# A change to a kernel

A Trainium2 kernel in Tile. Each change is traced through the code before it is run; then its result is given, and at the end why.

## The kernel

This version passes the check below. Lines that stand in the diff are not repeated here, as marked.

~~~python
import math
from collections import deque
from contextlib import ExitStack
import concourse.bass as bass
import concourse.tile as tile
from concourse import mybir
from concourse.masks import make_identity
from concourse._compat import with_exitstack
F32 = mybir.dt.float32
F32R = mybir.dt.float32r
I32 = mybir.dt.int32
AF = mybir.ActivationFunctionType
ALU = mybir.AluOpType
AX = mybir.AxisListType
PSUM = bass.MemoryType.PSUM
DRAM = bass.MemoryType.DRAM
P = 128
EPS = 1e-6
N_HEADS = 16
NB = 512
def raw(ap):
    return ap.bitcast(F32)
class InOrder:
    def __init__(self, tc, engine):
        self.tc, self.engine, self.before = tc, engine, None
    def __getattr__(self, name):
        call = getattr(self.engine, name)
        def ordered(*args, **kwargs):
            made = call(*args, **kwargs)
            ins = getattr(made, "ins", made)
            if self.before is not None:
                self.tc.add_manual_dep(
                    ins,
                    self.before,
                    mybir.DependencyInfo(mybir.DependencyClass.NoSync, mybir.DependencyReason.DATA),
                    reason="order",
                )
            self.before = ins.name
            return made
        return ordered
class Filler:
    def __init__(self):
        self.items, self.pieces, self.loaded = deque(), deque(), False
    def add(self, item):
        self.items.append(item)
    def left(self):
        return len(self.pieces) + sum(len(pieces) for _, pieces in self.items)
    def step(self):
        if not self.pieces:
            if not self.items:
                return
            load, pieces = self.items.popleft()
            if not self.loaded:
                load()
            self.pieces.extend(pieces)
            self.loaded = bool(self.items)
            if self.items:
                self.items[0][0]()
        self.pieces.popleft()()
@with_exitstack
def tile_cond_transformer_block(
    ctx: ExitStack,
    tc: tile.TileContext,
    x: bass.AP,
    cond_t: bass.AP,
    mod_w: bass.AP,
    mod_b: bass.AP,
    qk_w: bass.AP,
    vo_w: bass.AP,
    ffn_w: bass.AP,
    out: bass.AP,
):
    nc = tc.nc
    pe = InOrder(tc, nc.tensor)
    dve = InOrder(tc, nc.vector)
    act = InOrder(tc, nc.scalar)
    B, L, D = x.shape
    NF = ffn_w.shape[0]
    C = D // P
    DH = D // N_HEADS
    HG = P // DH
    T = L // P
    NH = L // NB
    TB = NB // P
    NT = B * T
    NBLK = NT // TB
    SCALE = 1.0 / math.sqrt(DH)
    KROWS = 3 * DH
    const = ctx.enter_context(tc.tile_pool(name="const", bufs=1))
    dram = ctx.enter_context(tc.tile_pool(name="dram", bufs=1, space=DRAM))
    keep = ctx.enter_context(tc.tile_pool(name="keep", bufs=2))
    ps = ctx.enter_context(tc.tile_pool(name="ps", bufs=2, space=PSUM))
    ident = const.tile([P, P], F32, tag="ident", name="ident")
    make_identity(nc, ident)
    ones = const.tile([P, DH], F32, tag="ones", name="ones")
    dve.memset(ones, 1.0)
    ssq1 = const.tile([P, NT], F32, tag="ssq1", name="ssq1")
    inv1 = const.tile([P, NT], F32, tag="inv1", name="inv1")
    def dram_tile(shape, name: str):
        return dram.tile(shape, F32, tag=name, name=name)
    x1_d = [dram_tile([P, D], f"x1d{t}") for t in range(NT)]
    ffn_d = [dram_tile([P, 2, 3 * D], f"ffnd{f}") for f in range(NF)]
# ... lines 103 to 120 stand in the diff
        dve.tensor_tensor(lo, src, raw(hi), ALU.subtract)
    def inverse_rms(r, ssq, name: str):
        n = ssq.shape[1]
        v, w = (const.tile([P, NT], F32, tag=f"rs{k}", name=f"{name}_{k}")[:, :n] for k in range(2))
        dve.tensor_scalar(v, ssq, 1.0 / D, EPS, ALU.mult, ALU.add)
        half = w.bitcast(I32)
        dve.tensor_scalar(half, v.bitcast(I32), 1, None, ALU.logical_shift_right)
        dve.tensor_scalar(r.bitcast(I32), half, -1.0, float(0x5F3759DF), ALU.mult, ALU.add)
        for _ in range(4):
            dve.tensor_tensor(w, r, r, ALU.mult)
            dve.tensor_tensor(w, w, v, ALU.mult)
            dve.tensor_scalar(w, w, -0.5, 1.5, ALU.mult, ALU.add)
            dve.tensor_tensor(r, r, w, ALU.mult)
    def condition(sb, norm: int, b: int, name: str):
        gb = sb.tile([P, 2, D], F32, tag="gb", name=f"gb{name}", bufs=1)
        nc.sync.dma_start(
            out=gb.rearrange("p s d -> p (s d)"),
            in_=mod_d[norm][b : b + 1].rearrange("o s d -> o (s d)").to_broadcast([P, 2 * D]),
        )
        return gb
# ... lines 141 to 156 stand in the diff
        fill.step()
    phase = ExitStack()
    phase_ps = ExitStack()
    early = ExitStack()
    sb = phase.enter_context(tc.tile_pool(name="sb", bufs=2))
    pj = early.enter_context(tc.tile_pool(name="pj", bufs=2, side="right"))
    ps_st = phase_ps.enter_context(tc.tile_pool(name="ps_st", bufs=2, space=PSUM))
    ps_s = phase_ps.enter_context(tc.tile_pool(name="ps_s", bufs=3, space=PSUM))
    ps_av = phase_ps.enter_context(tc.tile_pool(name="ps_av", bufs=1, space=PSUM))
    EB = 3
    kst = [sb.tile([P, HG, L], F32R, tag=f"kst{i}", name=f"kst{i}", bufs=1) for i in range(2)]
    for k in kst:
        nc.gpsimd.memset(raw(k[KROWS : KROWS + 1]), 1.0)
    qk_d, o_d, v_d = {}, {}, {}
    for b in range(B):
        for h in range(NH):
            o_d[b, h] = dram_tile([P, C, 2, NB], f"od{b}_{h}")
            for hg in range(C):
                for which in range(2):
                    qk_d[b, hg, which, h] = dram_tile([2, DH, HG, NB], f"qkd{b}_{hg}_{which}_{h}")
        v_d[b] = dram_tile([P, T, D], f"vd{b}")
    wqk_d = {(i, hg): dram_tile([P, 2 * D], f"wqkd{i}_{hg}") for i in range(2) for hg in range(C)}
    made = set()
    stored = set()
    got = {}
    yT, gbs = {}, {}
    def item_norm(b: int, h: int):
        xt = []
        t0 = b * T + h * TB
        def load():
            for i in range(TB):
                xt.append(pj.tile([P, D], F32, tag="xt", name=f"xt{t0 + i}", bufs=TB))
                nc.sync.dma_start(out=xt[i], in_=x_rows(x, t0 + i))
            if h == 0 and b:
                gbs[b] = condition(pj, 0, b, f"1_{b}")
# ... lines 192 to 198 stand in the diff
            prepare(0)
            prepare(1)
        def prepare(i: int):
            scaled(xt[i], inv1[:, t0 + i : t0 + i + 1], gbs[b])
        def one(i: int):
# ... lines 204 to 210 stand in the diff
        def load():
            name = f"{b}_{hg}_{which}"
            wt.append(pj.tile([P, 2, C, P], F32R, tag="wqk", name=f"wqk{name}", bufs=2))
            flat = wt[0].rearrange("p s c m -> p (s c m)")
            if (which, hg) in made:
# ... lines 216 to 233 stand in the diff
                dve.scalar_tensor_tensor(e[:, 1], pp[h], scale, raw(e[:, 0]), ALU.mult, ALU.subtract)
                for j in range(HG):
                    nc.sync.dma_start(
                        out=qk_d[b, hg, which, h][:, :, j, :].rearrange("s p n -> p s n"),
                        in_=raw(e[j * DH : (j + 1) * DH]),
# ... lines 239 to 273 stand in the diff
            nc.sync.dma_start(
# ... lines 275 to 302 stand in the diff
            inverse_rms(inv1[:, T:], ssq1[:, T:], "ir1")
    units = [(b, hg, h) for b in range(B) for hg in range(C) for h in range(NH)]
    NU = len(units)
    qst, vt = {}, {}
    def load_k(b: int, hg: int):
        assert (b, hg, 1) in stored
        k = kst[(b * C + hg) % 2]
        for h in range(NH):
            cols = slice(h * NB, (h + 1) * NB)
            src = qk_d[b, hg, 1, h].rearrange("s p j n -> (s p) j n")
            nc.sync.dma_start(out=raw(k[0:DH, :, cols]), in_=src[0:DH])
            nc.sync.dma_start(out=raw(k[DH:KROWS, :, cols]), in_=src)
    def load_v(b: int, hg: int):
        assert (b, "v") in stored
        vt[b, hg] = sb.tile([P, T, P], F32, tag="vt", name=f"vt{b}_{hg}")
        nc.sync.dma_start(out=vt[b, hg], in_=v_d[b][:, :, hg * P : (hg + 1) * P])
    def load_q(u: int):
        b, hg, h = units[u]
        q = sb.tile([P, HG, NB], F32R, tag="qst", name=f"qst{u}", bufs=3)
        assert (b, hg, 0) in stored
        src = qk_d[b, hg, 0, h].rearrange("s p j n -> (s p) j n")
        nc.sync.dma_start(out=raw(q[0 : 2 * DH]), in_=src)
        nc.sync.dma_start(out=raw(q[2 * DH : KROWS]), in_=src[0:DH])
        qst[u] = q
    nmax = {}
    NM = HG * TB * NH
    LEAD = 2 * HG
    def max_pass(n: int):
        u, n = divmod(n, NM)
        if u >= NU:
            return
        b, hg, _ = units[u]
        if n == 0:
            nmax[u] = sb.tile([P, 2, HG * TB], F32, tag="nmax", name=f"nmax{u}")
        half, j, qt = n % NH, n // NH // TB, n // NH % TB
        s = ps_s.tile([P, NB], F32, tag="s", name=f"s{u}_{n}")
        pe.matmul(
            s,
            qst[u][0:KROWS, j, qt * P : (qt + 1) * P],
            kst[(b * C + hg) % 2][0:KROWS, j, half * NB : (half + 1) * NB],
            start=True,
            stop=True,
        )
        dve.tensor_reduce(nmax[u][:, half, n // NH : n // NH + 1], s, AX.X, ALU.max, negate=True)
        if n == NM - 1:
            nm = sb.tile([P, HG * TB], F32, tag="nm", name=f"nm{u}")
# ... lines 349 to 355 stand in the diff
        rm = dram_tile([1, HG * NB], f"rm{u}")
        nc.sync.dma_start(out=rm.rearrange("o (p n) -> (o p) n", n=P), in_=raw(row))
        nc.sync.dma_start(out=raw(qst[u][KROWS : KROWS + 1]).rearrange("o j n -> o (j n)"), in_=rm)
    probs, accs, avs, recs = {}, {}, {}, {}
# ... lines 360 to 366 stand in the diff
            kst[(b * C + hg) % 2][0 : KROWS + 1, j, k * P : (k + 1) * P],
            qst[u][0 : KROWS + 1, j, :],
            start=True,
# ... lines 370 to 382 stand in the diff
            avs[u] = ps_av.tile([P, NB], F32, tag="av", name=f"av{u}")
        for j in range(HG):
            pe.matmul(
                avs[u][j * DH : (j + 1) * DH],
                vt[b, hg][:, k, j * DH : (j + 1) * DH],
                probs[u, k][:, j],
                start=(k == 0),
# ... lines 390 to 400 stand in the diff
        act.copy(sums, pp)
        few = sb.tile([P, NB // DH], F32, tag="few", name=f"few{u}")
        sd = dram_tile([HG, NB], f"sd{u}")
        for j in range(HG):
            nc.sync.dma_start(out=sd[j : j + 1], in_=sums[j * DH : j * DH + 1])
        nc.sync.dma_start(out=few, in_=sd.rearrange("j (p f) -> (j p) f", p=DH))
        recs[u] = few
    def normalize_inverse(u: int):
        few = recs[u]
# ... lines 410 to 416 stand in the diff
                in_=rd[j * DH : (j + 1) * DH].rearrange("(o p) f -> o (p f)", o=1).to_broadcast([DH, NB]),
# ... lines 418 to 433 stand in the diff
        fh[f] = pools["early" if f < 2 else "late"].tile([P, 3, D], F32R, tag=f"fh{f}", name=f"fh{f}", bufs=1)
        nc.sync.dma_start(out=raw(fh[f]).rearrange("p a d -> p (a d)"), in_=ffn_d[f][:, 0])
    def load_lo(n: int, f: int):
        lo = pools["early"].tile([P, 2, D], F32R, tag="gl", name=f"gl{n}_{f}")
        nc.sync.dma_start(out=raw(lo).rearrange("p a d -> p (a d)"), in_=ffn_d[f][:, 1, : 2 * D])
        lo2 = pools["early"].tile([P, D], F32R, tag="ol", name=f"ol{n}_{f}")
        nc.sync.dma_start(out=raw(lo2), in_=ffn_d[f][:, 1, 2 * D :])
        flo[n, f] = lo, lo2
    def item_norm2(n: int):
        xt, got2 = [], {}
        t0 = n * TB
        def load():
# ... lines 446 to 451 stand in the diff
            pool = pools["early"]
            ssq = pool.tile([P, TB], F32, tag="ssq", name=f"ssq2_{n}")
            got2["inv"] = pool.tile([P, TB], F32, tag="inv", name=f"inv2_{n}")
            for i in range(TB):
                scr = pool.tile([P, D], F32, tag="scr", name=f"sq2_{t0 + i}", bufs=1)
                act.activation(scr, xt[i], AF.Square, accum_out=ssq[:, i : i + 1])
            inverse_rms(got2["inv"], ssq, f"ir2_{n}")
            where = pools["late" if n % 2 else "early"]
            y2T[n] = where.tile([P, 2, C, NB], F32R, tag="y2T", name=f"y2T{n}", bufs=1)
            prepare(0)
            prepare(1)
        def prepare(i: int):
            scaled(xt[i], got2["inv"][:, i : i + 1], got2["gb"])
        def one(i: int):
# ... lines 466 to 472 stand in the diff
        def load():
            for i in range(TB):
                t = n * TB + i
                x1t.append(pools["early"].tile([P, D], F32, tag="x1", name=f"xb{t}", bufs=TB))
                nc.sync.dma_start(out=x1t[i], in_=x1_d[t])
                twice[t] = pools["late"].tile([P, D], F32, tag="xr", name=f"xr{t}", bufs=TB)
                nc.sync.dma_start(out=twice[t], in_=x_rows(x, t))
        def add():
            for i in range(TB):
                r = twice[n * TB + i]
                nc.gpsimd.tensor_tensor(r, r, x1t[i], ALU.add)
# ... lines 484 to 489 stand in the diff
            pp = ps_h.tile([P, NB], F32, tag="h", name=f"ph{n}_{f}_{a}")
            for c in range(C):
                cols = slice(c * P, (c + 1) * P)
                three(pp, fh[f][:, a, cols], lo[:, a, cols], y[:, 0, c], y[:, 1, c], c == 0, c == C - 1)
            parts.append(pp)
        gate, hid = parts
        act.activation(h, gate, AF.Sigmoid)
        dve.tensor_tensor(h, gate, h, ALU.mult)
        dve.tensor_tensor(h, hid, h, ALU.mult)
        act.copy(e[:, 0], h)
        nc.gpsimd.tensor_tensor(e[:, 1], h, raw(e[:, 0]), ALU.subtract)
        return e
    def accumulate(n: int, f: int, e):
        if f == 0:
            acc[n] = [ps_acc.tile([P, D], F32, tag=f"acc{i}", name=f"acc{n}_{i}") for i in range(TB)]
        lo = flo[n, f][1]
        for i in range(TB):
            cols = slice(i * P, (i + 1) * P)
            three(acc[n][i], e[:, 0, cols], e[:, 1, cols], fh[f][:, 2], lo, f == 0, f == NF - 1)
            if f == NF - 1:
                t = n * TB + i
                res = twice.pop(t)
                dve.tensor_tensor(res, acc[n][i], res, ALU.add)
                nc.sync.dma_start(out=x_rows(out, t), in_=res)
    def item_switch():
        def switch():
            early.close()
            pools["early"] = ctx.enter_context(
                tc.tile_pool(name="early", bufs=2, side="right", reuse_waits="tile")
            )
            for f in range(2):
# ... lines 521 to 540 stand in the diff
        cols = slice(2 * n, 2 * n + 2)
        flat = slice(2 * n * D, (2 * n + 2) * D)
        nc.scalar.dma_start(out=modw[:, cols].rearrange("p s d -> p (s d)"), in_=mod_w[:, flat])
        nc.scalar.dma_start(
            out=modb[:, cols].rearrange("p s d -> p (s d)"), in_=mod_b[:, flat].to_broadcast([P, 2 * D])
        )
    cond0 = const.tile([P, P], F32, tag="cond0", name="cond0")
# ... lines 548 to 580 stand in the diff
        if n == 0:
            for _ in range(2 * C):
                fill_step()
                done += 1
        max_pass(n)
        while done < 2 * C + (n + 1) * (todo - 2 * C - 8) // NM:
            fill_step()
            done += 1
    load_q(1)
    max_rows(0)
    load_v(0, 0)
    while done < todo:
# ... lines 593 to 605 stand in the diff
            fill.add(item_out(b, t))
# ... lines 607 to 613 stand in the diff
        nxt = divmod(b * C + hg + 1, C)
        for k in range(T):
            step = u * T + k
            due = -(-(step + 1) * total // (NU * T))
            for j in range(HG):
# ... lines 619 to 634 stand in the diff
                        weighted(u - 1, T - 1)
                elif spent < due:
                    fill.step()
# ... lines 638 to 669 stand in the diff
    accumulate(0, 1, e1)
    phase.close()
    pools["late"] = late = ctx.enter_context(tc.tile_pool(name="late", bufs=2, reuse_waits="tile"))
    before = None
    for t in range(T):
        fill.add(item_out(B - 1, t))
    for n in range(NBLK):
        if n + 1 < NBLK:
            fill.add(item_norm2(n + 1))
        fill.add(item_residual(n))
        start = 2 if n == 0 else 0
        for f in range(start, NF):
            if n == 0:
                load_hi(f)
            load_lo(n, f)
            e = hidden_in(late, "h", "he", n, f)
            if before is not None:
                accumulate(*before)
            before = (n, f, e)
            tick()
            for _ in range(-(-fill.left() // max(NF - 2 - f, 1))):
                fill_step()
    accumulate(*before)
def kernel(**inputs):
    import numpy as np
    import concourse.bacc as bacc
    from concourse.bass_utils import run_bass_kernel_spmd
    given = {k.removeprefix("L0_cond_"): np.asarray(a) for k, a in inputs.items()}
    x = given["x"]
    D = x.shape[2]
    C = D // P
    NF = given["gate_w"].shape[0] // P
    norms = ("g1", "b1", "g2", "b2")
    def blocks(w, n):
        return w.reshape(n, P, C, P).transpose(0, 3, 2, 1).reshape(n, P, D)
    arrays = {
        "x": x,
        "cond_t": given["cond_256"].T,
        "mod_w": np.concatenate([given[f"{n}w"].T for n in norms], axis=1),
        "mod_b": np.concatenate([given[f"{n}b"] for n in norms])[None],
        "qk_w": np.stack([blocks(given[w], C) for w in ("Wq", "Wk")]),
        "vo_w": np.stack([given[w].T.reshape(C, P, D) for w in ("Wv", "Wo")]),
        "ffn_w": np.concatenate(
            [
                blocks(given["gate_w"], NF),
                blocks(given["hid_w"], NF),
                given["out_w"].reshape(D, NF, P).transpose(1, 2, 0),
            ],
            axis=2,
        ),
    }
    arrays = {f"in_{k}": np.ascontiguousarray(a) for k, a in arrays.items()}
    nc = bacc.Bacc("TRN2", target_bir_lowering=False, num_devices=1)
    args = [
        nc.dram_tensor(k, a.shape, mybir.dt.from_np(a.dtype), kind="ExternalInput").ap() for k, a in arrays.items()
    ]
    args.append(nc.dram_tensor("out", x.shape, F32, kind="ExternalOutput").ap())
    with tile.TileContext(nc, schedule_with_timeline_sim=True) as tc:
        tile_cond_transformer_block(tc, *args)
    return run_bass_kernel_spmd(nc, [arrays], core_ids=[0]).results[0]["out"]
~~~

## The check

Each version is built for the chip and then run in the instruction-level simulator with its race detector on. The run must end, and the outputs must be finite and agree with the reference within bounds. A version can fail by a data race, a semaphore race, a deadlock, NaN or inf, wrong values, a read of memory that it has not written, or a refusal by the build. The simulator fills memory that was never written with NaN and refuses most reads of bytes that still belong to an earlier tile. Tile gives a tile its slot at its first write; tiles of one tag take their slots in the order in which the code first writes them, while other ready work may be reordered; a deadlock over slots is found when the kernel is built.

## Change 1, to the kernel above

~~~diff
--- before.py
+++ after.py
@@ -103,18 +103,29 @@
     mod_d = [dram_tile([B, 2, D], f"modd{n}") for n in range(2)]
     def x_rows(ap: bass.AP, t: int):
         return ap[t // T, (t % T) * P : (t % T + 1) * P, :]
-    waiting = []
-    def later(call, slots: int = 1):
-        waiting.append([slots, call])
+    urgent, lazy, count = [], [], {}
+    def later(call, tiles, slow: bool = False):
+        (lazy if slow else urgent).append((call, {id(t): t for t in tiles}))
+    def run(queue, w):
+        queue.remove(w)
+        w[0]()
+    def fresh(pool, shape, dtype, tag: str, name: str, bufs: int):
+        tiles = count.setdefault(tag, [])
+        if len(tiles) >= bufs:
+            for queue in (urgent, lazy):
+                for w in [w for w in queue if id(tiles[-bufs]) in w[1]]:
+                    run(queue, w)
+        tiles.append(pool.tile(shape, dtype, tag=tag, name=name, bufs=bufs))
+        return tiles[-1]
+    def bank(name: str, shape=(P, NB)):
+        return fresh(ps, list(shape), F32, "w", name, 2)
     def tick():
-        for w in waiting:
-            w[0] -= 1
-        due = [w for w in waiting if w[0] <= 0]
-        waiting[:] = [w for w in waiting if w[0] > 0]
-        for _, call in due:
-            call()
-    def flush():
-        while waiting:
+        for queue in (urgent, lazy):
+            if queue:
+                run(queue, queue[0])
+                return
+    def flush(until=lambda: False):
+        while (urgent or lazy) and not until():
             tick()
     def split(hi, lo, src):
         act.copy(hi, src)
@@ -141,16 +152,22 @@
     def scaled(xt, inv, gb):
         dve.scalar_tensor_tensor(xt, xt, inv, gb[:, 0], ALU.mult, ALU.mult)
         nc.gpsimd.tensor_tensor(xt, xt, gb[:, 1], ALU.add)
-    def turned(norm: int, t: int, xn, yh, yl):
-        pt = ps.tile([P, C, P], F32, tag="w", name=f"pn{norm}_{t}")
+    def turned(norm: int, t: int, xn, yh, yl, done: set):
+        pt = bank(f"pn{norm}_{t}", (P, C, P))
         for c in range(C):
             pe.transpose(pt[:, c], xn[:, c * P : (c + 1) * P], ident)
         act.copy(yh, pt)
-        later(lambda: dve.tensor_tensor(yl, pt, raw(yh), ALU.subtract))
+        def rest():
+            dve.tensor_tensor(yl, pt, raw(yh), ALU.subtract)
+            done.add((norm, t))
+        later(rest, (pt,))
     def three(out_ap, wh, wl, mh, ml, first: bool, last: bool):
         pe.matmul(out_ap, wl, mh, start=first, stop=False)
         pe.matmul(out_ap, wh, ml, start=False, stop=False)
         pe.matmul(out_ap, wh, mh, start=False, stop=last)
+    turned_t = set()
+    def need(norm: int, block: int):
+        flush(lambda: all((norm, block * TB + i) in turned_t for i in range(TB)))
     fill = Filler()
     def fill_step():
         tick()
@@ -192,7 +209,7 @@
         def begin():
             if b == 0:
                 for i in range(TB):
-                    scr = sb.tile([P, D], F32, tag="stage", name=f"sq1_{t0 + i}", bufs=2)
+                    scr = fresh(sb, [P, D], F32, "stage", f"sq1_{t0 + i}", 2)
                     act.activation(scr, xt[i], AF.Square, accum_out=ssq1[:, t0 + i : t0 + i + 1])
                 inverse_rms(inv1[:, t0 : t0 + TB], ssq1[:, t0 : t0 + TB], f"ir1_{h}")
             yT[b, h] = pj.tile([P, 2, C, NB], F32R, tag="yT", name=f"yT{b}_{h}", bufs=2)
@@ -204,7 +221,7 @@
             if i + 2 < TB:
                 prepare(i + 2)
             cols = slice(i * P, (i + 1) * P)
-            turned(0, t0 + i, xt[i], yT[b, h][:, 0, :, cols], yT[b, h][:, 1, :, cols])
+            turned(0, t0 + i, xt[i], yT[b, h][:, 0, :, cols], yT[b, h][:, 1, :, cols], turned_t)
         return load, [begin] + [lambda i=i: one(i) for i in range(TB)]
     def item_qk(b: int, hg: int, which: int):
         wt, pp = [], {}
@@ -216,18 +233,19 @@
                 nc.sync.dma_start(out=raw(flat), in_=wqk_d[which, hg])
             else:
                 made.add((which, hg))
-                st = sb.tile([P, D], F32, tag="stage", name=f"st{name}", bufs=2)
+                st = fresh(sb, [P, D], F32, "stage", f"st{name}", 2)
                 nc.sync.dma_start(out=st, in_=qk_w[which, hg])
                 split(flat[:, :D], flat[:, D:], st)
                 nc.sync.dma_start(out=wqk_d[which, hg], in_=raw(flat))
         def piece(h: int, c: int):
             if c == 0:
-                pp[h] = ps.tile([P, NB], F32, tag="w", name=f"pqk{b}_{hg}_{which}_{h}")
+                pp[h] = bank(f"pqk{b}_{hg}_{which}_{h}")
+            need(0, b * NH + h)
             w, y = wt[0], yT[b, h]
             three(pp[h], w[:, 0, c], w[:, 1, c], y[:, 0, c], y[:, 1, c], c == 0, c == C - 1)
             if c < C - 1:
                 return
-            e = sb.tile([P, 2, NB], F32R, tag="e", name=f"qke{b}_{hg}_{which}_{h}", bufs=EB)
+            e = fresh(sb, [P, 2, NB], F32R, "e", f"qke{b}_{hg}_{which}_{h}", EB)
             scale = 1.0 if which else SCALE
             act.mul(e[:, 0], pp[h], scale)
             def rest():
@@ -239,35 +257,40 @@
                     )
                 if h == NH - 1:
                     stored.add((b, hg, which))
-            later(rest, 2)
+            later(rest, (pp[h], e))
         return load, [lambda h=h, c=c: piece(h, c) for h in range(NH) for c in range(C)]
-    def weights_vo(i: int):
-        if i not in got:
-            wt = keep.tile([P, 2, C, D], F32R, tag="wvo", name=f"wvo{i}", bufs=1)
-            for c in range(C):
-                st = sb.tile([P, D], F32, tag="stage", name=f"stvo{i}_{c}", bufs=2)
-                nc.sync.dma_start(out=st, in_=vo_w[i, c])
-                split(wt[:, 0, c], wt[:, 1, c], st)
-            got[i] = wt
+    def item_vo(i: int):
+        st = {}
+        def fetch(c: int):
+            if c < C:
+                st[c] = fresh(sb, [P, D], F32, "stage", f"stvo{i}_{c}", 2)
+                nc.sync.dma_start(out=st[c], in_=vo_w[i, c])
+        def load():
+            got[i] = keep.tile([P, 2, C, D], F32R, tag="wvo", name=f"wvo{i}", bufs=1)
+            fetch(0)
+        def piece(c: int):
+            fetch(c + 1)
+            split(got[i][:, 0, c], got[i][:, 1, c], st[c])
+        return load, [lambda c=c: piece(c) for c in range(C)]
     def item_v(b: int, t: int):
         pp = []
         def piece(c: int):
             if c == 0:
-                pp.append(ps.tile([P, NB], F32, tag="w", name=f"pv{b}_{t}"))
+                pp.append(bank(f"pv{b}_{t}"))
+            need(0, b * NH + t // TB)
             wt, y = got[0], yT[b, t // TB]
             cols = slice(t % TB * P, (t % TB + 1) * P)
             three(pp[0], y[:, 0, c, cols], y[:, 1, c, cols], wt[:, 0, c], wt[:, 1, c], c == 0, c == C - 1)
             if c == C - 1:
-                ve = keep.tile([P, D], F32, tag="xo", name=f"ve{b}_{t}")
+                ve = fresh(keep, [P, D], F32, "xo", f"ve{b}_{t}", 2)
                 act.copy(ve, pp[0])
                 nc.sync.dma_start(out=v_d[b][:, t, :], in_=ve)
                 if t == T - 1:
                     stored.add((b, "v"))
-        return lambda: weights_vo(0), [lambda c=c: piece(c) for c in range(C)]
+        return lambda: None, [lambda c=c: piece(c) for c in range(C)]
     def item_out(b: int, t: int):
         o, r, pp = [], [], []
         def load():
-            weights_vo(1)
             assert (b, t // TB, "o") in stored
             o.append(keep.tile([P, C, 2, P], F32R, tag="ot", name=f"ot{b}_{t}"))
             cols = slice(t % TB * P, (t % TB + 1) * P)
@@ -275,28 +298,31 @@
                 out=raw(o[0]).rearrange("p c s n -> p (c s) n"),
                 in_=o_d[b, t // TB][:, :, :, cols].rearrange("p c s n -> p (c s) n"),
             )
-            r.append(keep.tile([P, D], F32, tag="xo", name=f"xo{b}_{t}"))
+            r.append(fresh(keep, [P, D], F32, "xo", f"xo{b}_{t}", 2))
             nc.sync.dma_start(out=r[0], in_=x_rows(x, b * T + t))
         def piece(c: int):
             if c == 0:
-                pp.append(ps.tile([P, NB], F32, tag="w", name=f"po{b}_{t}"))
+                pp.append(bank(f"po{b}_{t}"))
             wt = got[1]
             three(pp[0], o[0][:, c, 0], o[0][:, c, 1], wt[:, 0, c], wt[:, 1, c], c == 0, c == C - 1)
             if c == C - 1:
-                dve.tensor_tensor(r[0], pp[0], r[0], ALU.add)
-                nc.sync.dma_start(out=x1_d[b * T + t], in_=r[0])
+                def rest():
+                    dve.tensor_tensor(r[0], pp[0], r[0], ALU.add)
+                    nc.sync.dma_start(out=x1_d[b * T + t], in_=r[0])
+                    stored.add((b, t, "x1"))
+                later(rest, (pp[0], r[0]))
         return load, [lambda c=c: piece(c) for c in range(C)]
     def split_ffn(f: int, a: int):
-        st = sb.tile([P, D], F32, tag="stage", name=f"fst{f}_{a}", bufs=2)
+        st = fresh(sb, [P, D], F32, "stage", f"fst{f}_{a}", 2)
         nc.sync.dma_start(out=st, in_=ffn_w[f, :, a * D : (a + 1) * D])
-        e = sb.tile([P, 2, D], F32R, tag="e", name=f"fse{f}_{a}", bufs=EB)
+        e = fresh(sb, [P, 2, D], F32R, "e", f"fse{f}_{a}", EB)
         act.copy(e[:, 0], st)
         def rest():
             dve.tensor_tensor(e[:, 1], st, raw(e[:, 0]), ALU.subtract)
             nc.sync.dma_start(out=ffn_d[f][:, :, a * D : (a + 1) * D], in_=raw(e))
-        later(rest, 2)
+        later(rest, (st, e), True)
     def square(t: int):
-        st = sb.tile([P, D], F32, tag="stage", name=f"xs{t}", bufs=2)
+        st = fresh(sb, [P, D], F32, "stage", f"xs{t}", 2)
         nc.sync.dma_start(out=st, in_=x_rows(x, t))
         act.activation(st, st, AF.Square, accum_out=ssq1[:, t : t + 1])
         if t == NT - 1:
@@ -349,7 +375,7 @@
             dve.tensor_tensor(nm, nmax[u][:, 0], nmax[u][:, 1], ALU.min)
             nmax[u] = nm
     def max_rows(u: int):
-        pm = ps.tile([P, P], F32, tag="w", name=f"pm{u}")
+        pm = bank(f"pm{u}", (P, P))
         pe.transpose(pm[0 : HG * TB], nmax[u], ident)
         row = sb.tile([HG * TB, P], F32R, tag="row", name=f"row{u}")
         act.copy(row, pm[0 : HG * TB])
@@ -360,7 +386,7 @@
     def weights(u: int, k: int, j: int):
         b, hg, _ = units[u]
         if j == 0:
-            probs[u, k] = sb.tile([P, HG, NB], F32, tag="prob", name=f"prob{u}_{k}", bufs=3)
+            probs[u, k] = fresh(sb, [P, HG, NB], F32, "prob", f"prob{u}_{k}", 3)
         st = ps_st.tile([P, NB], F32, tag="st", name=f"st{u}_{k}_{j}")
         pe.matmul(
             st,
@@ -370,13 +396,21 @@
             stop=True,
         )
         act.activation(probs[u, k][:, j], st, AF.Exp)
+    summed_t = set()
     def summed(u: int, k: int):
         if k == 1:
             accs[u] = sb.tile([P, HG, NB], F32, tag="acc", name=f"acc{u}", bufs=1)
             nc.gpsimd.tensor_tensor(accs[u], probs[u, 0], probs[u, 1], ALU.add)
         elif k > 1:
-            eng = dve if k == T - 1 else nc.gpsimd
-            eng.tensor_tensor(accs[u], accs[u], probs[u, k], ALU.add)
+            if k < T - 1:
+                nc.gpsimd.tensor_tensor(accs[u], accs[u], probs[u, k], ALU.add)
+                return
+            for j in range(HG):
+                a = accs[u][:, j]
+                def add(a=a, j=j):
+                    dve.tensor_tensor(a, a, probs[u, k][:, j], ALU.add)
+                    summed_t.add((u, j))
+                later(add, (probs[u, k],), True)
     def weighted(u: int, k: int):
         b, hg, h = units[u]
         if k == 0:
@@ -390,11 +424,12 @@
                 stop=(k == T - 1),
             )
         if k == T - 1:
-            a = sb.tile([P, NB], F32, tag="avs", name=f"avs{u}", bufs=1)
+            a = fresh(sb, [P, NB], F32, "avs", f"avs{u}", 1)
             act.copy(a, avs[u])
             avs[u] = a
     def normalize_sums(u: int):
-        pp = ps.tile([P, NB], F32, tag="w", name=f"psum{u}")
+        flush(lambda: all((u, j) in summed_t for j in range(HG)))
+        pp = bank(f"psum{u}")
         for j in range(HG):
             pe.matmul(pp[j * DH : (j + 1) * DH], ones, accs[u][:, j], start=True, stop=True)
         sums = sb.tile([P, NB], F32, tag="sums", name=f"sums{u}", bufs=1)
@@ -410,7 +445,7 @@
         dve.reciprocal(few, few)
         rd = dram_tile([P, NB // DH], f"rd{u}")
         nc.sync.dma_start(out=rd, in_=few)
-        recs[u] = sb.tile([P, NB], F32, tag="recb", name=f"recb{u}", bufs=1)
+        recs[u] = fresh(sb, [P, NB], F32, "recb", f"recb{u}", 1)
         for j in range(HG):
             nc.sync.dma_start(
                 out=recs[u][j * DH : (j + 1) * DH],
@@ -418,16 +453,18 @@
             )
     def normalize(u: int):
         b, hg, h = units[u]
-        o = avs[u]
-        dve.tensor_tensor(o, o, recs[u], ALU.mult)
-        e = sb.tile([P, 2, NB], F32R, tag="e", name=f"oe{u}", bufs=EB)
-        act.copy(e[:, 0], o)
-        def rest():
-            dve.tensor_tensor(e[:, 1], o, raw(e[:, 0]), ALU.subtract)
-            nc.sync.dma_start(out=o_d[b, h][:, hg], in_=raw(e))
-            if hg == C - 1:
-                stored.add((b, h, "o"))
-        later(rest, 2)
+        o, rec = avs[u], recs[u]
+        def scale():
+            dve.tensor_tensor(o, o, rec, ALU.mult)
+            e = fresh(sb, [P, 2, NB], F32R, "e", f"oe{u}", EB)
+            act.copy(e[:, 0], o)
+            def rest():
+                dve.tensor_tensor(e[:, 1], o, raw(e[:, 0]), ALU.subtract)
+                nc.sync.dma_start(out=o_d[b, h][:, hg], in_=raw(e))
+                if hg == C - 1:
+                    stored.add((b, h, "o"))
+            later(rest, (o, e), True)
+        later(scale, (o, rec), True)
     fh, flo, y2T, acc, twice = {}, {}, {}, {}, {}
     pools = {}
     def load_hi(f: int):
@@ -446,6 +483,7 @@
             pool = pools["early"]
             for i in range(TB):
                 xt.append(pool.tile([P, D], F32, tag="x1", name=f"x1_{t0 + i}", bufs=TB))
+                assert (t0 // T, t0 % T + i, "x1") in stored
                 nc.sync.dma_start(out=xt[i], in_=x1_d[t0 + i])
             got2["gb"] = condition(pool, 1, n * TB // T, f"2_{n}")
         def begin():
@@ -466,7 +504,7 @@
             if i + 2 < TB:
                 prepare(i + 2)
             cols = slice(i * P, (i + 1) * P)
-            turned(1, t0 + i, xt[i], y2T[n][:, 0, :, cols], y2T[n][:, 1, :, cols])
+            turned(1, t0 + i, xt[i], y2T[n][:, 0, :, cols], y2T[n][:, 1, :, cols], turned_t)
         return load, [begin] + [lambda i=i: one(i) for i in range(TB)]
     def item_residual(n: int):
         x1t = []
@@ -484,6 +522,7 @@
         return load, [add]
     def hidden(n: int, f: int, h, e):
         parts = []
+        need(1, n)
         y = y2T[n]
         lo = flo[n, f][0]
         for a in range(2):
@@ -521,20 +560,30 @@
                 load_hi(f)
                 load_lo(0, f)
         return lambda: None, [switch]
-    def batch_items(b: int):
-        for h in range(NH):
-            yield item_norm(b, h)
-        for hg in range(C):
-            for which in (1, 0):
-                yield item_qk(b, hg, which)
-            if hg == 0:
-                for t in range(T):
-                    yield item_v(b, t)
-    first = list(batch_items(0))
-    (load_n0, n0), (load_n1, n1), (load_k0, k0), (load_q0, q0) = first[:4]
+    def joined(items, pieces):
+        def load():
+            for item in items:
+                item[0]()
+        return load, pieces
+    def item_norm_qk(b: int):
+        n, k, q = item_norm(b, 1), item_qk(b, 0, 1), item_qk(b, 0, 0)
+        kq = k[1][:C] + q[1][:C]
+        pieces = n[1][:1]
+        for i in range(TB):
+            pieces += kq[2 * i : 2 * i + 2] + [n[1][1 + i]]
+        return joined((n, k, q), pieces + k[1][C:] + q[1][C:])
+    def item_qk_norm(b: int):
+        k, q, n = item_qk(b, C - 1, 1), item_qk(b, C - 1, 0), item_norm(b + 1, 0)
+        kq = k[1][C:] + q[1][C:]
+        pieces = k[1][:1] + [lambda: (q[0](), k[1][1]())] + k[1][2:C] + q[1][:C] + n[1][:1] + kq[:C]
+        for i in range(TB):
+            pieces += [n[1][1 + i], kq[C + i]]
+        return joined((k, n), pieces)
     condT = const.tile([P, B], F32, tag="condT", name="condT")
     nc.scalar.dma_start(out=condT, in_=cond_t)
-    load_n0()
+    n0 = item_norm(0, 0)
+    nkq = item_norm_qk(0)
+    n0[0]()
     modw = sb.tile([P, 4, D], F32, tag="prob", name="modw", bufs=3)
     modb = sb.tile([P, 4, D], F32, tag="prob", name="modb", bufs=3)
     for n in range(2):
@@ -548,33 +597,32 @@
     dve.tensor_copy(cond0, condT[:, 0:1].to_broadcast([P, P]))
     gbs[0] = pj.tile([P, 2, D], F32, tag="gb", name="gb1_0", bufs=1)
     for s in range(2):
-        pm = ps.tile([P, D], F32, tag="w", name=f"pgb{s}")
+        pm = bank(f"pgb{s}")
         pe.matmul(pm, cond0, modw[:, s], start=True, stop=True)
         dve.tensor_tensor(gbs[0][:, s], pm, modb[:, s], ALU.add)
-    load_k0()
-    load_q0()
+    item_w = item_vo(0)
+    nkq[0]()
     def conditions():
         rows = sb.tile([B, 4, D], F32, tag="prob", name="modr", bufs=3)
         for s in range(4):
-            pm = ps.tile([P, D], F32, tag="w", name=f"pmod{s}")
+            pm = bank(f"pmod{s}")
             pe.matmul(pm[0:B], condT, modw[:, s], start=True, stop=True)
             dve.tensor_tensor(rows[:, s], pm[0:B], modb[0:B, s], ALU.add)
         for n in range(2):
             nc.sync.dma_start(out=mod_d[n], in_=rows[:, 2 * n : 2 * n + 2])
-    load_n1()
-    sequence = n0 + [n1[0]]
-    for i in range(TB):
-        sequence += (k0 + q0)[2 * i : 2 * i + 2] if i < TB // 2 else q0[2 * (i - TB // 2) : 2 * (i - TB // 2) + 2]
-        sequence.append(n1[1 + i])
-    sequence += k0[C:] + q0[C:]
-    for call in sequence:
+    item_w[0]()
+    for call in n0[1] + nkq[1]:
         tick()
         call()
     flush()
     load_k(0, 0)
     load_q(0)
-    for it in first[NH + 2 : NH + 2 + T + 2]:
-        fill.add(it)
+    for call in item_w[1]:
+        call()
+    for t in range(T):
+        fill.add(item_v(0, t))
+    for which in (1, 0):
+        fill.add(item_qk(0, 1, which))
     todo = fill.left()
     done = 0
     for n in range(NM):
@@ -593,13 +641,21 @@
         fill_step()
         done += 1
     conditions()
+    flush()
     for n in range(NM, NM + LEAD):
         max_pass(n)
-    for it in first[NH + 2 + T + 2 :]:
-        fill.add(it)
-    for b in range(1, B):
-        for it in batch_items(b):
-            fill.add(it)
+    for b in range(B):
+        if b:
+            fill.add(item_norm_qk(b))
+            for t in range(T):
+                fill.add(item_v(b, t))
+            if b == B - 1:
+                fill.add(item_vo(1))
+        for hg in range(1 if b else 2, C - 1 if b < B - 1 else C):
+            for which in (1, 0):
+                fill.add(item_qk(b, hg, which))
+        if b < B - 1:
+            fill.add(item_qk_norm(b))
     fill.add(item_switch())
     for b in range(B - 1):
         for t in range(T):
@@ -607,7 +663,6 @@
     fill.add(item_norm2(0))
     total = fill.left()
     spent = 0
-    MK, MJ = 6, 0
     squares = deque(range(T, NT))
     chunks = deque((f, a) for f in range(NF) for a in range(3))
     for u, (b, hg, h) in enumerate(units):
@@ -619,16 +674,17 @@
                 tick()
                 weights(u, k, j)
                 max_pass(step * HG + j + NM + LEAD)
-                if j == 0 and u:
-                    if k == 0:
+                if j == 1:
+                    if u and k == 0:
                         summed(u - 1, T - 1)
-                    if k == 4:
+                    if u and k == 2:
+                        normalize_sums(u - 1)
+                    if u and k == 4:
                         normalize_inverse(u - 1)
-                    if k == 7:
+                    if u and k == 6:
                         normalize(u - 1)
-                if (k, j) == (1, 2) and u:
-                    normalize_sums(u - 1)
-                if j == 1:
+                    if k == 6 and u + 1 < NU:
+                        max_rows(u + 1)
                     if k:
                         weighted(u, k - 1)
                     elif u:
@@ -638,32 +694,30 @@
                     spent += 1
                 if j == 2 and k:
                     summed(u, k - 1)
-                if j == MJ and k == MK and u + 1 < NU:
-                    max_rows(u + 1)
                 if j in (1, 3) and squares:
                     square(squares.popleft())
+                if j == 1 and u >= 3 and chunks and k % 4 == 1:
+                    split_ffn(*chunks.popleft())
             if k == 1 and h == 0 and nxt[0] < B:
                 load_k(*nxt)
             if k == 2 and h == 1 and nxt[0] < B:
                 load_v(*nxt)
             if k == 3 and u + 2 < NU:
                 load_q(u + 2)
-            if u >= 3 and chunks and k % 4 == 1:
-                split_ffn(*chunks.popleft())
-    tick()
     summed(NU - 1, T - 1)
+    flush()
     weighted(NU - 1, T - 1)
     phase_ps.close()
     ps_h = ctx.enter_context(tc.tile_pool(name="ps_h", bufs=2, space=PSUM, reuse_waits="tile"))
     ps_acc = ctx.enter_context(tc.tile_pool(name="ps_acc", bufs=1, space=PSUM, reuse_waits="tile"))
-    def hidden_in(pool, th: str, te: str, n: int, f: int, **kw):
-        h = pool.tile([P, NB], F32, tag=th, name=f"h{n}_{f}")
-        e = pool.tile([P, 2, NB], F32R, tag=te, name=f"he{n}_{f}", **kw)
+    def hidden_in(pool, th: str, te: str, n: int, f: int, bufs: int = 2):
+        h = fresh(pool, [P, NB], F32, th, f"h{n}_{f}", 2)
+        e = fresh(pool, [P, 2, NB], F32R, te, f"he{n}_{f}", bufs)
         return hidden(n, f, h, e)
-    e0 = hidden_in(sb, "stage", "e", 0, 0, bufs=EB)
+    e0 = hidden_in(sb, "stage", "e", 0, 0, EB)
     normalize_sums(NU - 1)
     normalize_inverse(NU - 1)
-    e1 = hidden_in(sb, "stage", "e", 0, 1, bufs=EB)
+    e1 = hidden_in(sb, "stage", "e", 0, 1, EB)
     accumulate(0, 0, e0)
     normalize(NU - 1)
     flush()
~~~

### Trace

1. The hunks in order:
- Deferral: one slot-counted list becomes `urgent` and `lazy` queues. `fresh` keeps a list per tag, and `bank` does so for PSUM tag "w" (2 slots). `tick` runs one call.
- `turned` records `(norm, t)`; `need` flushes until a block is recorded.
- `item_norm`, `item_qk`, `split_ffn`, `square`: "stage" (2) and "e" (3) go through `fresh`.
- `item_vo` replaces `weights_vo`: one "stage" tile is fetched ahead of each split into "wvo".
- `item_v`, `item_out`: "xo" goes through `fresh`; the residual add is deferred and "x1" recorded.
- `max_rows`, `weights`, `summed`, `weighted`, `normalize_*`: "w", "prob", "avs", "recb" change; the last add becomes four lazy adds.
- `item_norm2`, `hidden`: an assertion and `need`.
- `batch_items` goes; `joined`, `item_norm_qk`, `item_qk_norm` arrive, touching "xt", "wqk", "yT", "gb".
- Startup order, fill list, unit loop and tail are rearranged.

2. Sizes. `h == 1`, `nmax` with 2 halves and `j in (1, 3)` fit NH=2, L=1024, T=8, TB=4. `pp[0]` of width NB takes `wt[:, 0, c]` of width D, so D=512, C=4, DH=32, HG=4, KROWS=96. B is not printed. In the passing code, `assert (b, "v") in stored` runs at u=7, k=2, step 58, and needs 32+10+16+32 = 90 pieces. With B=2 the total is 176 and due is ceil(59\*176/128) = 82, which is too few. So B is above 2. With B=4 the total is 452, NU\*T is 256, and due is 105.

3. Do the asserts on `stored` still hold at B=4? New totals: batch 0 gives 16+21 = 37; each middle batch 21+32+32+21 = 106; the last 21+32+4+48 = 105; then 1, 96 and 5, in all 456. At step 58 due is ceil(59\*456/256) = 106, against 37+21+32 = 90. At step 122 due is 220 against 196. At step 186 due is 334 against 302. These close. `load_k(0, 3)` at step 33 has due 61 against 37, so its pieces are traced, and urgent ticks go first.

4. Startup "stage". `item_w[0]()` fetches stage tile vo0, read only in `for call in item_w[1]`. In between, `begin` takes four scratch tiles twice. Does scratch 1 wait for vo0, whose reader is later on the ordered ACT chain? A slot comes from the free pool at first write. Scratch 0 takes the other slot and is free after its `act.activation`, so scratch 1 takes that one. vo0 may keep its slot. The order k, q, vo0, scratch never needs more than two live tiles.

5. `fresh` and nested deferral. `scale` queues `rest` holding `o`; `fresh` for "avs" takes its list before running `scale`. Can `rest` be left behind? `normalize(u-1)` is at k=6, j=1, and the next "avs" at k=0, j=1 of the next unit. That gives 8 ticks, two of which are needed, beside a few urgent ones. It closes on the usual path. `rest` also reads "e" after `act.copy(e[:, 0], o)`, in order.

6. The "wqk" tag. Its only allocation is `wt.append(pj.tile([P, 2, C, P], F32R, tag="wqk", ..., bufs=2))`, unchanged and not through `fresh`. Two slots serve every K and Q weight tile. Filler runs the next load early:
`self.loaded = bool(self.items)` / `if self.items: self.items[0][0]()`
and only then `self.pieces.popleft()()`. Before, every item held one "wqk" tile, so current plus next filled two slots.

7. First trips of the new list. For b=0 it holds `item_qk(0,2,1)`, `item_qk(0,2,0)`, `item_qk_norm(0)`, then `item_norm_qk(1)`. At the start of `item_qk(0,2,0)`, the load of `item_qk_norm(0)` runs `joined((k, n), ...)`: tile A = wqk0_3_1. With the tile of (0,2,0), two are live. The Q tile is left out on purpose and made by `lambda: (q[0](), k[1][1]())`, the second piece.

8. Start of `item_qk_norm(0)`. Before its first piece, the filler calls the load of `item_norm_qk(1)`, which is `joined((n, k, q), ...)`. It creates B = wqk1_0_1 and C' = wqk1_0_0 and writes both at once by `nc.sync.dma_start(out=raw(flat), in_=wqk_d[which, hg])`, since (1,0) and (0,0) are in `made`. Piece 0 follows, then piece 1 calls `q[0]()`: D' = wqk0_3_0, first written by `split(flat[:, :D], flat[:, D:], st)`. Code order of first writes is A, B, C', D'.

9. Slots by hand. A has slot 0. The tile of (0,2,0) is fully read, so B takes its slot 1. C' needs A or B released. B is read only in the pieces of `item_norm_qk(1)`. A is last read in `kq = k[1][C:] + q[1][C:]`, which the piece list places after `q[1][:C]`. Those four Q pieces read D'. D' comes after C' in write order, and even alone would find both slots held by A and B.

10. Could PE take A's last reads before D' is ready? All matmuls go through `pe = InOrder(...)`, which adds a dependency on the previous TensorE instruction. So `three(...)` for k h=1 cannot pass `three(...)` for q h=0. The cycle is: C' waits for the release of A; that waits for PE reads behind the read of D'; that waits for D's write; that waits for C' and a slot. B cannot release either, as its readers are later still on PE. No call in a queue names a "wqk" tile, so `fresh` and `flush` change nothing.

11. Can B or C' be written later to avoid it? Tiles of one tag are first written in code order, and here that order is fixed by the filler. The same pattern repeats at every batch boundary, and B of 2 or more is enough to reach it.

12. Neighbouring tags. "xt" (4): the four of `item_norm(1,0)`, then four of `item_norm(1,1)` whose DMAs wait for reads already ahead of anything needing them. "yT" (2): `n[1][:1]` comes after all h=0 K and Q pieces of batch 0, so yT(0,0) can be freed and yT(0,1) stays. "gb" (1): written anew after its last use by batch 0. "wvo" (1): first written in `piece(0)` after the last `item_v` reads. None of these closes a cycle.

13. Operands. The four lazy adds use DVE on SBUF; `need` is satisfied by queued `rest` calls; `normalize_sums` flushes until `summed_t` is full. No GpSimd operand is moved to PSUM. The startup loads K and Q for batch 0 by hand, with exactly two "wqk" tiles.

14. Weighing. The "wqk" cycle rests on printed lines, holds on every schedule and is met when slots are assigned at build, before any value is computed. The nested `scale` case is only possible. The forecast is a slot deadlock, found while building, at the prefetch of `item_norm_qk(1)` inside `item_qk_norm(0)`.

Verdict before the run: it deadlocks (chance of passing: 7 in 100).

### Result

The version deadlocked.

~~~text
DeadlockException: Deadlock detected!
Tile xt12_1318 (needed by I-1319, InstDMACopy from kernel.py::206) is waiting for a slot of tag 'xt' of pool 'pj' (bufs=4); all of that tag's slots are held by xt10_1096, xt11_1098, xt8_1092, xt9_1094.
Tile vt0_2_2233 (needed by I-2234, InstDMACopy from kernel.py::344) is waiting for a slot of tag 'vt' of pool 'sb' (bufs=2); all of that tag's slots are held by vt0_0_793, vt0_1_1455.
Tile gb1_2_3941 (needed by I-3942, InstDMACopy from kernel.py::147) is waiting for a slot of tag 'gb' of pool 'pj' (bufs=1); all of that tag's slots are held by gb1_1_1100.
Tile qst4_1891 (needed by I-1892, InstDMACopy from kernel.py::350) is waiting for a slot of tag 'qst' of pool 'sb' (bufs=3); all of that tag's slots are held by qst1_783, qst2_1076, qst3_1521.
Tile wqk1_0_0_1328 (needed by I-1329, InstDMACopy from kernel.py::233) is waiting for a slot of tag 'wqk' of pool 'pj' (bufs=2); all of that tag's slots are held by wqk0_3_1_1086, wqk1_0_1_1326.
Tile xs27_1388 (needed by I-1389, InstDMACopy from kernel.py::326) is waiting for a slot of tag 'stage' of pool 'sb' (bufs=2); all of that tag's slots are held by st0_3_0_1353, xs26_1373.
Tile st1_1_3_1382 (needed by I-1383, InstMatmult from kernel.py::29) is waiting for a slot of tag 'st' of pool 'ps_st' (bufs=2); all of that tag's slots are held by st1_1_1_1362, st1_1_2_1376.
If the tiles on a line above must be live at the same time, raise bufs= for their tag or give some of them another tag.
  line 781, in kernel: with tile.TileContext(nc, schedule_with_timeline_sim=True) as tc:
~~~

## Trying a fix

Steps 7 to 10 found this: wqk1_0_0 waits for a slot of 'wqk' held by wqk0_3_1 and wqk1_0_1. A repair must write wqk0_3_0 before either batch 1 tile; later batch boundaries share the same builder, so one edit mends them all.

~~~diff
--- before.py
+++ after.py
@@ -569,8 +569,8 @@
         n, k, q = item_norm(b, 1), item_qk(b, 0, 1), item_qk(b, 0, 0)
         kq = k[1][:C] + q[1][:C]
-        pieces = n[1][:1]
+        pieces = [lambda: (k[0](), q[0](), n[1][0]())] if b else n[1][:1]
         for i in range(TB):
             pieces += kq[2 * i : 2 * i + 2] + [n[1][1 + i]]
-        return joined((n, k, q), pieces + k[1][C:] + q[1][C:])
+        return joined((n,) if b else (n, k, q), pieces + k[1][C:] + q[1][C:])
     def item_qk_norm(b: int):
         k, q, n = item_qk(b, C - 1, 1), item_qk(b, C - 1, 0), item_norm(b + 1, 0)
~~~

The prefetch now makes only "xt" tiles. Both new "wqk" tiles come in the first piece of item_norm_qk, after every read of wqk0_3_1 and wqk0_3_0 has been issued, so two slots suffice. Startup and the piece count stay the same. The "xt" prefetch waits only for reads that no longer depend on it. The remaining risk is a second cycle hidden behind this one, in the deferred calls on "w", "stage" or "e"; it looks moderate. Chance of passing: 77 in 100.

The patched version passed the check.

The run confirms that this order of writes fits two slots; no chip ran it. It cures the fault and gives up only the early load of the next batch's first K and Q weights. The cause's "must" is too strong: it holds for the piece order and the two slots of one tag as kept. The forecast's "no longer depend on it" is false of "xt": those reads never depended on the prefetch itself, but on wqk1_0_0.

## Why change 1 failed

The section on the check gives the rule that a tag's tiles take their slots in the order of their first writes, and the message shows that a write waits until a slot is released. Before the change, each item held at most one "wqk" tile, so the current item and the prefetched one fitted `bufs=2`. The joined items hold two each, which removed that protection.

On a chip. The build stops while the instructions are being ordered, so no program exists and nothing reaches a chip.

The trace in hindsight. Steps 7 to 10 decided the case and hold.

Step 6 is false in "every item held one "wqk" tile". `item_v` and `item_norm` held none; the true count is at most one.

Step 11 is false in "B of 2 or more is enough to reach it". With B=2 the new total is 37+105+1+32+5 = 180, and due at step 58 is ceil(59\*180/128) = 83, short of the 90 pieces that `assert (b, "v") in stored` needs, so the assertion fires first (not run).

The tile xs27 means that B is at least 4, which agrees with step 3. Step 12 on "xt" stands: the patched version keeps that early load and passes, so its printed wait was a consequence. The nested `scale` case of step 5 did not fail the patched version; whether `rest` is left behind is decided by the order in which the code makes its calls, not by the schedule.

To carry over. When work items are merged under a filler that runs the next item's load early, list the first writes of each shared tag in call order and check that no prefetched tile comes before one needed to release the slots it waits for.
